# A change to a kernel

A Trainium2 kernel in raw Bass. Each change is traced through the code before it is run; then its result is given, and at the end why.

## The inputs

From the reference program:

~~~python
kernel_name = 'mk_adaln_d1_jaxref_r4_0fc955'
~~~

The reference program's inputs, by name, type and shape:

~~~text
L0_attn_x: float32 [2, 2048, 256]
L0_attn_ln_w: float32 [256]
L0_attn_ln_b: float32 [256]
L0_attn_f_W_in: float32 [1024, 256]
L0_attn_f_W_conv: float32 [512, 4]
L0_attn_f_b_conv: float32 [512]
L0_attn_f_W_x: float32 [48, 512]
L0_attn_f_W_dt: float32 [512, 16]
L0_attn_f_b_dt: float32 [512]
L0_attn_f_A_log: float32 [512, 16]
L0_attn_f_D: float32 [512]
L0_attn_f_W_out: float32 [256, 512]
L0_attn_b_W_in: float32 [1024, 256]
L0_attn_b_W_conv: float32 [512, 4]
L0_attn_b_b_conv: float32 [512]
L0_attn_b_W_x: float32 [48, 512]
L0_attn_b_W_dt: float32 [512, 16]
L0_attn_b_b_dt: float32 [512]
L0_attn_b_A_log: float32 [512, 16]
L0_attn_b_D: float32 [512]
L0_attn_b_W_out: float32 [256, 512]
L0_ffn_gate_w: float32 [8, 256]
L0_ffn_w1: float32 [8, 256, 256]
L0_ffn_b1: float32 [8, 256]
L0_ffn_w2: float32 [8, 256, 256]
L0_ffn_b2: float32 [8, 256]
L0_ffn_w3: float32 [8, 256, 256]
L0_ffn_b3: float32 [8, 256]
L0_ffn_sw1: float32 [512, 256]
L0_ffn_sw2: float32 [512, 256]
L0_ffn_sw3: float32 [256, 512]
L0_c: float32 [2, 256]
L0_wmod: float32 [256, 1536]
~~~

## The kernel

This version passes the check below. Parts that the changes do not touch are left out, as marked.

~~~python
from contextlib import ExitStack
import concourse.bass as bass
from concourse import mybir
ALU = mybir.AluOpType
ACT = mybir.ActivationFunctionType
AX_X = mybir.AxisListType.X
F32 = mybir.dt.float32
U32 = mybir.dt.uint32
I32 = mybir.dt.int32
P = 128
BATCH, SEQ, DM = 2, 2048, 256
DI = 2 * DM
# ... lines 13 to 16 left out
TB = 512
NBLK = BATCH * SEQ // TB
SEG = SEQ // TB
NT = TB // P
KD = DM // P
NC = DI // P
GN = 4
NG = DS // GN
CH = P // GN
UNITS = NC * GN
STEPS = 2 * NBLK
ALL_UNITS = STEPS * UNITS
RING = 6
DBU = 3
NE = 8
EPS = 1e-5
ROWS = 2 * DS
PAIRS = 2 * BATCH * SEQ
TILES = PAIRS // P + NE
T3 = NBLK * NT
UNROLL = 4
FILLS = 9
# ... lines 39 to 60 stand in the diff
    return U + 1 - pool_mults(U)
def pool_mults(U):
    return (U + 1) // GN
def mixer_and_experts(nc, A, out):
    with ExitStack() as top:
        sem = lambda name: top.enter_context(nc.semaphore(name))
        dram = lambda name, shape: nc.dram_tensor(name, shape, F32, kind="Internal").ap()
        xnT_dram = dram("xnT_scratch", (NBLK, P, KD * TB))
# ... lines 69 to 74 stand in the diff
        mod_dram = dram("mod_scratch", (P, BATCH * 4 * DM))
        psum = top.enter_context(nc.psum_tensor("psum", [P, 8, TB], F32))
        keep = lambda name, shape, dt=F32: top.enter_context(nc.sbuf_tensor(name, shape, dt))
        ident = keep("ident", [P, P])
        mix = ExitStack()
        sb2 = lambda name, shape, dt=F32: mix.enter_context(nc.sbuf_tensor(name, shape, dt))
        w_in = sb2("w_in", [P, 2, KD, 2 * DI])
        w_x = sb2("w_x", [P, 2, NC, 48])
        w_dt = sb2("w_dt", [48, DI])
        w_out = sb2("w_out", [P, 2, NC, DM])
        neg_a = sb2("neg_a", [P, 2, UNITS, NG])
        b_conv = sb2("b_conv", [P, 2, NC])
        b_dt = sb2("b_dt", [P, 2, NC])
# ... lines 88 to 108 left out
        xnT_out = sb1("xnT_out", [P, 2, KD, TB])
# ... lines 110 to 114 left out
        xnT = sb2("xnT", [P, 2, KD, TB])
        xc = sb2("xc", [P, 2, NC, TB])
        dt = sb2("dt", [P, NC, TB])
        dtu = sb2("dtu", [P, NC, TB])
        sp_tmp = sb2("sp_tmp", [P, NC, TB])
        t_blk = sp_tmp[:, 0:2, :].rearrange("p a b -> p (a b)")
        x_dbl = sp_tmp[0:48, NC - 1, :]
        xp = sb2("xp", [P, 2, TB + HALO])
        halo = sb2("halo", [P, 2, NC, HALO])
        taps = sb2("taps", [P, 2, TAPS, P])
        sz = sb2("sz", [P, NC, TB])
        b_rep = sb2("b_rep", [P, 2, NG, TB])
        c_rep = sb2("c_rep", [P, 2, NG, TB])
        dt_rep = sb2("dt_rep", [P, 2, GN, TB])
        dtu_rep = sb2("dtu_rep", [P, 1, TB])
        dbu = sb2("dbu", [P, DBU, NG, TB])
        hst = sb2("hst", [P, RING, NG, TB])
        state = sb2("state", [P, 2, UNITS, NG, 1])
        mix.close()
        PS_A, PS_U, PS_Y, PS_P = 0, 4, 5, 6
# ... lines 135 to 156 left out
        h2T_r = sb3("h2T_r", [P, KD, TB])
        h2T_s = sb3("h2T_s", [P, KD, TB])
        g_silu = sb3("g_silu", [P, 2, TB])
# ... lines 160 to 166 left out
        before = sb3("before", [P, P])
# ... lines 168 to 227 left out
        xnT_loaded = [sem("xnT_loaded0"), sem("xnT_loaded1")]
        taps_loaded = [sem("taps_loaded0"), sem("taps_loaded1")]
        bank_full = [sem("bank_full0"), sem("bank_full1")]
        bank_free = [sem("bank_free0"), sem("bank_free1")]
        xp_ready = sem("xp_ready")
        bc_stored = sem("bc_stored")
        b_loaded = sem("b_loaded")
        c_loaded = sem("c_loaded")
        dt_stored = sem("dt_stored")
        dt_loaded = [sem("dt_loaded0"), sem("dt_loaded1")]
        sp_relu = sem("sp_relu")
        sp_exp = sem("sp_exp")
        sp_done = sem("sp_done")
# ... lines 241 to 247 stand in the diff
        scan_done = sem("scan_done")
        prod_done = sem("prod_done")
        state_saved = sem("state_saved")
        chunk_summed = sem("chunk_summed")
        yg_done = sem("yg_done")
        t_loaded = sem("t_loaded")
        t_stored = sem("t_stored")
        zeroed = sem("zeroed")
        fills = sem("fills")
        zeros_set = sem("zeros_set")
        f_gate_loaded = sem("f_gate_loaded")
        f_sw_loaded = sem("f_sw_loaded")
        f_w_loaded = sem("f_w_loaded")
# ... lines 261 to 313 left out
        def wait_apart(eng):
            eng.sem_inc(waited, 1)
        def take_bank(pe, kind, q, index):
            n = BANK_USE[kind, q, index]
# ... lines 318 to 320 left out
        def filled(eng, kind, q, index):
            n = BANK_USE[kind, q, index]
            eng.wait_ge(bank_full[n % 2], n // 2 + 1)
            return PS_P + n % 2, bank_free[n % 2]
        def drained(eng, kind, q, index):
            n = BANK_USE[kind, q, index]
            eng.wait_ge(bank_free[n % 2], n // 2 + 1)
        def mult_ready(eng, U):
            if on_pool(U):
                eng.wait_ge(pool_mult_done, pool_mults(U))
            else:
                eng.wait_ge(vector_mult_done, vector_mults(U))
# ... lines 333 to 335 left out
        def b_ready(eng, U):
            eng.wait_ge(b_loaded, 16 * GN * (U // UNITS + 1))
# ... lines 338 to 355 left out
        def _(sp):
# ... lines 357 to 364 left out
            for dst, name in ((neg_a, "a_log"), (w_in, "w_in"), (w_x, "w_x"), (w_out, "w_out"), (w_dt, "w_dt"),
                              (w_conv, "w_conv"), (b_conv, "b_conv"), (b_dt, "b_dt"), (d_skip, "d_skip")):
# ... lines 367 to 397 left out
            def load_xnT(q):
                if q >= 2:
                    filled(sp, "z", q - 2, 3)
                sp.dma_start(xnT[:, q % 2].rearrange("p k t -> p (k t)"), xnT_dram[block_of(q)]
                             ).then_inc(xnT_loaded[q % 2], 16)
            def load_taps(q, c):
                if NC * q + c >= 2:
                    filled(sp, "conv", *divmod(NC * q + c - 2, NC))
                sp.dma_start(taps[:, c % 2].rearrange("p t m -> p (t m)"), taps_dram[NC * (q % 2) + c]
                             ).then_inc(taps_loaded[c % 2], 16)
            def spread_rows(q):
                drained(sp, "xdbl", q, 0)
                if q >= 2:
                    sp.wait_ge(b_loaded, 16 * GN * (q - 1))
                    sp.wait_ge(c_loaded, 16 * GN * (q - 1))
# ... lines 413 to 416 left out
                if q >= 2:
                    last = UNITS * (q - 1) - 1
# ... lines 419 to 421 left out
                for wide, is_c, loaded in ((b_rep, 0, b_loaded), (c_rep, 1, c_loaded)):
                    for a in range(GN):
                        sp.dma_start(wide[a * CH:(a + 1) * CH, q % 2, :, :],
                                     bc_dram[q % 2, is_c, :, :, a, :].broadcast_to((CH, NG, TB))
                                     ).then_inc(loaded, 16)
            def store_dt(q, c):
                sp.wait_ge(dt_done, NC * q + c + 1)
                if q >= 2:
                    sp.wait_ge(dt_loaded[c % 2], 16 * GN * ((NC * (q - 2) + c) // 2 + 1))
                sp.dma_start(dt_dram[q % 2, c].rearrange("j d t -> (j d) t"), dt[:, c, :]).then_inc(dt_stored, 16)
            def spread_dt(q, c):
                G = NC * q + c
                sp.wait_ge(dt_stored, 16 * (G + 1))
                if G >= 2:
                    sp.wait_ge(exp_done, NG * GN * (G - 1))
# ... lines 437 to 442 stand in the diff
                sp.wait_ge(dt_done, NC * min(q + 1, STEPS - 1) + 2)
                sp.dma_start(t_blk, t_dram[block_of(q)]).then_inc(t_loaded, 16)
            def store_sum(q):
                for b in range(2):
                    drained(sp, "out", q, b)
                sp.dma_start(t_dram[block_of(q)], t_blk).then_inc(t_stored, 16)
            load_xnT(0)
            load_xnT(1)
            for k in range(6):
                load_taps(*divmod(k, NC))
                if k == 3:
                    spread_rows(0)
# ... lines 455 to 460 stand in the diff
                if q + 1 < STEPS:
                    load_taps(q + 1, 2)
# ... lines 463 to 483 stand in the diff
            sp.wait_ge(t_stored, 16 * STEPS)
            meet(sp, 2)
            for dst, name in ((gate, "gate"), (fmod, None)):
                sp.dma_start(dst[:], mod_dram if name is None else A[name]).then_inc(f_gate_loaded, 16)
            def load_block(n, half):
                sp.dma_start(x1[:, rows_of(n), :].rearrange("p t d -> p (t d)"),
                             A["x"][bass.ds(n, 1)].rearrange("k p n -> (k p) n")).then_inc(f_in[half], 16)
                sp.dma_start(tin[:, half].rearrange("p t d -> p (t d)"),
                             t_dram[bass.ds(n, 1)].rearrange("k p n -> (k p) n")).then_inc(f_in[half], 16)
            load_block(0, 0)
            load_block(1, 1)
            for dst, name in ((sw1, "sw1"), (sw2, "sw2"), (sw3, "sw3")):
                sp.dma_start(dst[:], A[name]).then_inc(f_sw_loaded, 16)
# ... lines 497 to 534 left out
        def _(pool):
# ... lines 536 to 542 left out
            for n, away in enumerate(range(-P + CH, P, CH)):
# ... lines 544 to 562 left out
            pool.wait_ge(w_loaded, 16 * 9)
            for D in range(2):
                for c in range(NC):
                    nc.gpsimd.tensor_tensor(
                        taps_out[:, NC * D + c], ident[:].rearrange("p (a m) -> p a m", a=1).broadcast_to((P, TAPS, P)),
                        w_conv[:, D, c, :].rearrange("p (t a) -> p t a", a=1).broadcast_to((P, TAPS, P)),
                        ALU.mult).then_inc(taps_built, 1)
            nc.gpsimd.memset(no_halo[:], 0.0).then_inc(zeroed, 1)
            meet(pool, 1)
            def add_dt(q, c):
                if c == 0:
                    pool.wait_ge(sp_done, q + 1)
                nc.gpsimd.tensor_tensor(dt[:, c, :], dt[:, c, :], sp_tmp[:, c, :], ALU.add).then_inc(dt_done, 1)
# ... lines 576 to 586 stand in the diff
                                        b_rep[:, U // UNITS % 2, :, :], ALU.mult).then_inc(pool_mult_done, 1)
            def weigh(U):
                q = U // UNITS
                if U % UNITS == 0:
                    pool.wait_ge(c_loaded, 16 * GN * (q + 1))
                pool.wait_ge(scan_done, NG * (U + 1))
                pool.wait_ge(state_saved, U + 1)
                h = hst[:, U % RING, :, :]
                nc.gpsimd.tensor_tensor(h, h, c_rep[:, q % 2, :, :], ALU.mult).then_inc(prod_done, 1)
            for c in range(2):
                add_dt(0, c)
# ... lines 598 to 605 stand in the diff
                    add_dt(q, 2)
                if t == 3:
                    step_input(q, 2)
                if t == 4:
# ... lines 610 to 623 stand in the diff
            nc.gpsimd.memset(lower[:], 1.0).then_inc(f_const, 1)
            nc.gpsimd.memset(before[:], 1.0).then_inc(f_const, 1)
            nc.gpsimd.memset(ones[:], 1.0).then_inc(f_const, 1)
            pool.wait_ge(f_const, 4)
            nc.gpsimd.affine_select(out=lower[:], in_=lower[:], compare_op=ALU.is_gt, fill=0.0, base=0,
                                    pattern=[[1, NE], [-1, NE]], channel_multiplier=0).then_inc(f_const, 1)
            nc.gpsimd.affine_select(out=before[:], in_=before[:], compare_op=ALU.is_gt, fill=0.0, base=0,
                                    pattern=[[1, P]], channel_multiplier=-1).then_inc(f_const, 1)
            nc.gpsimd.iota(count_i[:], pattern=[[1, TILES]], base=0, channel_multiplier=0).then_inc(f_count, 1)
            pool.wait_ge(f_count, 1)
            nc.gpsimd.tensor_copy(tile_no[:], count_i[:]).then_inc(f_const, 1)
            pool.wait_ge(f_gate_loaded, 32)
# ... lines 636 to 679 left out
        def _(act):
            act.wait_ge(w_mod_loaded, 16 * 4)
            for k in range(KD):
                for b in range(BATCH):
                    nc.scalar.activation(c_wide[:, k, b, :], cT[:, k, b:b + 1].broadcast_to((P, P)),
                                         ACT.Silu).then_inc(c_ready, 1)
            for b in range(BATCH):
                for j in range(3):
                    act.wait_ge(mod_full, 3 * b + j + 1)
                    nc.scalar.activation(mod[:, b, 2 * j:2 * j + 2, :].rearrange("p a d -> p (a d)"),
                                         psum[:, 3 * b + j, :], ACT.Copy).then_inc(mod_copied, 1)
            for b in range(BATCH):
                act.wait_ge(p1_shift, b + 1)
                with act.Fori(0, SEG * NT) as t:
                    tile = bass.ds(t + b * SEG * NT, 1)
                    nc.scalar.activation(H[:, tile, :].rearrange("p a n -> p (a n)"),
                                         X[:, tile, :].rearrange("p a n -> p (a n)"), ACT.Identity,
                                         scale=rstd[:, 0, tile], bias=shift[:, tile]).then_inc(p1_first, 1)
# ... lines 698 to 700 left out
            for D in range(2):
                for c in range(NC):
                    nc.scalar.activation(diag_d[:, D, c, :], ident[:], ACT.Copy, scale=d_skip[:, D, c:c + 1]
                                         ).then_inc(diag_done, 1)
            def copy_xnT(k):
                for half in range(2):
                    for kd in range(KD):
# ... lines 708 to 710 left out
                        nc.scalar.activation(xnT_out[:, half, kd, :], psum[:, 2 * half + kd, :], ACT.Identity,
                                             scale=ln_w[:, kd:kd + 1], bias=ln_b[:, kd:kd + 1]
# ... lines 713 to 717 left out
            def copy_xp(q, c):
                k = NC * q + c
                D = q % 2
                before, body, after = ((slice(0, HALO), slice(HALO, HALO + TB), slice(TB - HALO, TB)) if D == 0 else
                                       (slice(TB, TB + HALO), slice(0, TB), slice(0, HALO)))
                if k >= 2:
                    filled(act, "conv", *divmod(k - 2, NC))
                if q // 2 % SEG == 0:
                    nc.scalar.activation(xp[:, c % 2, before], no_halo[:], ACT.Copy).then_inc(xp_ready, 1)
                else:
                    act.wait_ge(xp_ready, 3 * (k - 2 * NC + 1))
                    nc.scalar.activation(xp[:, c % 2, before], halo[:, D, c, :], ACT.Copy).then_inc(xp_ready, 1)
                bank, free = filled(act, "x", q, c)
                nc.scalar.activation(xp[:, c % 2, body], psum[:, bank, :], ACT.Copy).then_inc(xp_ready, 1)
# ... lines 732 to 748 stand in the diff
                nc.scalar.activation(x_dbl, psum[0:48, bank, :], ACT.Copy).then_inc(free, 1)
            def softplus(q, c):
                if q > 0:
                    act.wait_ge(dtu_done, NC * (q - 1) + c + 1)
                    act.wait_ge(dt_stored, 16 * (NC * (q - 1) + c + 1))
                if c == 0 and q >= 2:
                    act.wait_ge(t_stored, 16 * (q - 1))
                if c == NC - 1:
                    act.wait_ge(bc_stored, 16 * (q + 1))
                bank, free = filled(act, "dt", q, c)
                nc.scalar.activation(dt[:, c, :], psum[:, bank, :], ACT.Relu,
                                     bias=b_dt[:, q % 2, c:c + 1]).then_inc(sp_relu, 1)
                nc.scalar.activation(sp_tmp[:, c, :], psum[:, bank, :], ACT.Abs,
                                     bias=b_dt[:, q % 2, c:c + 1]).then_inc(free, 1)
                drained(act, "dt", q, c)
                nc.scalar.activation(sp_tmp[:, c, :], sp_tmp[:, c, :], ACT.Exp, scale=-1.0).then_inc(sp_exp, 1)
# ... lines 765 to 776 stand in the diff
                act.wait_ge(scan_done, NG * (U + 1))
                nc.scalar.activation(state[:, q % 2, u, :, :], hst[:, U % RING, :, last:last + 1], ACT.Copy
                                     ).then_inc(state_saved, 1)
            def decay(U, i):
                q, u = divmod(U, UNITS)
                G, j = divmod(U, GN)
                K = NG * U + i
                if j == 0 and i == 0:
                    act.wait_ge(dt_loaded[G % 2], 16 * GN * (G // 2 + 1))
                if K >= 4:
                    act.wait_ge(scan_done, K - 3)
                nc.scalar.activation(psum[:, PS_A + i, :], dt_rep[:, G % 2, j, :], ACT.Exp,
                                     scale=neg_a[:, q % 2, u, i:i + 1]).then_inc(exp_done, 1)
            act.wait_ge(zeroed, 1)
            for pair in range(2):
# ... lines 792 to 805 stand in the diff
                for n in range(NG):
# ... lines 807 to 849 stand in the diff
                for kd in range(KD):
                    act.wait_ge(t_full[kd], use + 1)
                    nc.scalar.activation(dst[:, kd, :], psum[:, kd, :], ACT.Copy).then_inc(t_free[kd], 1)
            def turned_router(n):
                if not (isinstance(n, int) and n == 0):
                    act.wait_ge(f_logits, n)
                copy_turned(h2T_r, turn_router(n))
            def turned_shared(j):
                if not (isinstance(j, int) and j == 0):
                    act.wait_ge(s_u_full, NC * j)
                copy_turned(h2T_s, turn_shared(j))
            def exp_scores(n):
                act.wait_ge(f_shift, n + 1)
                nc.scalar.activation(score[:, rows_of(n), :], score[:, rows_of(n), :], ACT.Exp).then_inc(f_exp, 1)
            def silu_shared(c, j):
# ... lines 865 to 867 left out
                nc.scalar.activation(g_silu[:, c % 2, :], psum[:, 3 + c % 2, :], ACT.Silu).then_inc(s_silu, 1)
# ... lines 869 to 883 left out
            def copy_tile(s, r):
# ... lines 885 to 887 left out
                nc.scalar.activation(xtT[:, r % 2, :], psum[:, r % 2, 0:DM], ACT.Copy).then_inc(xtT_copied, 1)
            def silu_tile(s, r):
# ... lines 890 to 892 left out
                nc.scalar.activation(hs[:, r % 2, :], hx[:, r, 0:DM], ACT.Silu).then_inc(hs_done, 1)
            def copy_hidden(s, r):
# ... lines 895 to 897 left out
                nc.scalar.activation(hsT[:, r % 2, :], psum[:, 4 + r % 2, 0:DM], ACT.Copy).then_inc(hsT_copied, 1)
# ... lines 899 to 912 left out
        def _(dve):
# ... lines 914 to 941 left out
            for n, j in enumerate((2, 5)):
# ... lines 943 to 965 left out
                                            ALU.mult).then_inc(p1_scaled, 1)
            dve.wait_ge(w_loaded, 16 * 9)
            dve.wait_ge(neg_a_done, 1)
            nc.vector.tensor_scalar(neg_a[:], neg_a[:], -1.0, None, ALU.mult).then_inc(w_out_done, 1)
            nc.vector.tensor_scalar(w_out[:], w_out[:], 0.5, None, ALU.mult).then_inc(w_out_done, 1)
            for b in range(BATCH):
                statistics(H, 1, b, h_done)
            for b in range(BATCH):
                dve.wait_ge(p1_rstd, BATCH + b + 1)
                with dve.Fori(0, SEG) as s:
                    for tt in range(NT):
                        normalise(X, H, 1, s * NT + (b * span + tt))
# ... lines 978 to 984 stand in the diff
                    dve.wait_ge(t_loaded, 16 * (q + 1))
                bank, free = filled(dve, "out", q, b)
# ... lines 987 to 993 stand in the diff
                                        psum[:, PS_U:PS_U + 1, :].broadcast_to((P, NG, TB)),
                                        b_rep[:, U // UNITS % 2, :, :], ALU.mult).then_inc(vector_mult_done, 1)
            def scan(U, i):
                q, u = divmod(U, UNITS)
                backward = q % 2 == 1
                if i == 0:
                    mult_ready(dve, U)
                    if U >= RING:
                        dve.wait_ge(chunk_summed, (U - RING) // GN + 1)
                start = 0.0 if q // 2 % SEG == 0 else state[:, q % 2, u, i, :]
                dve.wait_ge(exp_done, NG * U + i + 1)
                nc.vector.tensor_tensor_scan(
                    time_order(hst[:, U % RING, i, :], backward), time_order(psum[:, PS_A + i, :], backward),
                    time_order(dbu[:, U % DBU, i, :], backward), start, ALU.mult, ALU.add).then_inc(scan_done, 1)
            multiply(0)
            for T in range(ALL_UNITS):
                q, t = divmod(T, UNITS)
                if T + 1 < ALL_UNITS and not on_pool(T + 1):
                    multiply(T + 1)
                if t == 4 and q > 0:
# ... lines 1014 to 1026 stand in the diff
            meet(dve, 2)
            def row(n, j, count):
                return fmod[:, bass.ds(n // SEG, 1), j:j + 1, :].rearrange(
                    "p a b d -> p (a b) d").broadcast_to((P, count, DM))
            def norm_statistics(n, k, half):
                dve.wait_ge(f_in[half], 32 * k + 32)
                block_x1 = x1[:, rows_of(n), :]
                nc.vector.tensor_tensor(tin[:, half], tin[:, half], row(n, 0, NT), ALU.mult).then_inc(f_x1, 1)
                dve.wait_ge(f_x1, 2 * n + 1)
                nc.vector.tensor_tensor(block_x1, block_x1, tin[:, half], ALU.add).then_inc(f_x1, 1)
                dve.wait_ge(f_x1, 2 * n + 2)
                for tt in range(NT):
                    nc.vector.bn_stats(fstats[:, tt, :], x1[:, bass.ds(n * NT + tt, 1), :].rearrange(
# ... lines 1040 to 1157 left out
            def scale_tokens(m):
                k, i = divmod(m, NBLK)
# ... lines 1160 to 1240 left out
        def _(pe):
            pe.wait_ge(c_ready, 4)
            for b in range(BATCH):
                for j in range(3):
                    for k in range(KD):
                        ins = nc.tensor.matmul(psum[:, 3 * b + j, :], c_wide[:, k, b, :],
                                               w_mod[:, k, j * TB:(j + 1) * TB], start=(k == 0), stop=(k == KD - 1))
# ... lines 1248 to 1264 left out
            def project_x(q, c):
                if c == 0:
                    pe.wait_ge(xnT_loaded[q % 2], 16 * (q // 2 + 1))
                bank, full = take_bank(pe, "x", q, c)
                for k in range(KD):
                    ins = nc.tensor.matmul(psum[:, bank, :], w_in[:, q % 2, k, c * P:(c + 1) * P],
                                           xnT[:, q % 2, k, :], start=(k == 0), stop=(k == KD - 1))
                ins.then_inc(full, 1)
            def project_z(q, c):
                bank, full = take_bank(pe, "z", q, c)
                for k in range(KD):
                    ins = nc.tensor.matmul(psum[:, bank, :], w_in[:, q % 2, k, DI + c * P:DI + (c + 1) * P],
                                           xnT[:, q % 2, k, :], start=(k == 0), stop=(k == KD - 1))
                ins.then_inc(full, 1)
            def convolve(q, c):
# ... lines 1280 to 1282 left out
                bank, full = take_bank(pe, "conv", q, c)
                for j in range(TAPS):
                    at = j if q % 2 == 0 else HALO - j
                    ins = nc.tensor.matmul(psum[:, bank, :], taps[:, c % 2, j, :], xp[:, c % 2, at:at + TB],
                                           start=(j == 0), stop=(j == TAPS - 1))
                ins.then_inc(full, 1)
            def project_out(q, b):
                if b == 0:
                    pe.wait_ge(yg_done, NC * (q + 1))
                bank, full = take_bank(pe, "out", q, b)
                for half in range(2):
                    tok = slice((2 * b + half) * P, (2 * b + half + 1) * P)
                    for c in range(NC):
                        ins = nc.tensor.matmul(psum[:, bank, half * DM:(half + 1) * DM],
                                               sz[:, c, tok], w_out[:, q % 2, c, :],
# ... lines 1298 to 1305 stand in the diff
                                           start=(c == 0), stop=(c == NC - 1))
                ins.then_inc(full, 1)
            def project_dt(q, c):
                if c == 0:
                    drained(pe, "xdbl", q, 0)
                bank, full = take_bank(pe, "dt", q, c)
                rows = slice(ROWS, ROWS + DR) if q % 2 == 0 else slice(0, DR)
                nc.tensor.matmul(psum[:, bank, :], w_dt[rows, c * P:(c + 1) * P], x_dbl[rows, :],
                                 start=True, stop=True).then_inc(full, 1)
# ... lines 1315 to 1328 stand in the diff
            def sum_chunk(G):
                q, c = divmod(G, NC)
                if G > 0:
                    pe.wait_ge(yg_done, G)
                nc.tensor.matmul(psum[:, PS_Y, :], diag_d[:, q % 2, c, :], xc[:, q % 2, c, :], start=True, stop=False)
                pe.wait_ge(prod_done, GN * (G + 1))
                for i in range(NG):
                    for j in range(GN):
                        ins = nc.tensor.matmul(psum[CH * j:CH * (j + 1), PS_Y, :], same[:, 0:CH],
                                               hst[:, (GN * G + j) % RING, i, :], start=False, stop=(i == NG - 1))
                ins.then_inc(chunk_summed, 1)
            pe.wait_ge(w_out_done, 2)
            pe.wait_ge(diag_done, 2 * NC)
            pe.wait_ge(same_set, 8)
            for pair in range(2):
                for c in (2 * pair, 2 * pair + 1):
                    project_x(0, c)
                for c in (2 * pair, 2 * pair + 1):
                    convolve(0, c)
            project_xdbl(0)
            for c in range(NC):
                project_dt(0, c)
# ... lines 1351 to 1363 stand in the diff
                        convolve(q + 1, 1)
                    if t == 2:
                        project_x(q + 1, 2)
                        project_x(q + 1, 3)
                if t == 3 and q > 0:
# ... lines 1369 to 1381 stand in the diff
                    if t == 7:
                        convolve(q + 1, 3)
                    if t == 8:
                        project_xdbl(q + 1)
# ... lines 1386 to 1394 stand in the diff
                        project_x(q + 2, 1)
                    if t == 15:
                        convolve(q + 2, 0)
            sum_chunk(ALL_UNITS // GN - 1)
            for b in range(2):
                project_out(STEPS - 1, b)
            meet(pe, 2)
            def turn(i, use):
                for kd in range(KD):
                    if use > 0:
                        pe.wait_ge(t_free[kd], use)
                    for tt in range(NT):
                        ins = nc.tensor.transpose(psum[:, kd, tt * P:(tt + 1) * P],
# ... lines 1408 to 1423 left out
            def shared_hidden(c, j):
                for bank, w, free, full in ((3, sw1, s_silu, s_g_full), (5, sw2, s_u, s_u_full)):
                    if NC * j + c > 1:
                        pe.wait_ge(free, NC * j + c - 1)
                    for k in range(KD):
                        ins = nc.tensor.matmul(psum[:, bank + c % 2, :], w[:, k, c * P:(c + 1) * P], h2T_s[:, k, :],
# ... lines 1430 to 1533 left out
def states_on_partitions(w):
    w = w.reshape(NC * GN, CH, NG, GN)
    return w.transpose(3, 1, 0, 2).reshape(P, UNITS, NG)
def lay_out(inputs):
    import numpy as np
    a = {k.replace("L0_", ""): np.asarray(v) for k, v in inputs.items()}
    both = lambda name: (a["attn_f_" + name], a["attn_b_" + name])
    stack = lambda parts: np.stack(parts, axis=1)
    out = {
        "x": a["attn_x"].reshape(NBLK, NT, P, DM).transpose(0, 2, 1, 3).reshape(NBLK, P, NT * DM),
        "cT": on_partitions(a["c"].T),
# ... lines 1545 to 1547 left out
        "w_in": stack([on_partitions(w.T) for w in both("W_in")]),
        "w_x": stack([on_partitions(w.T) for w in (np.concatenate([both("W_x")[0][DR:], both("W_x")[0][:DR]]),
                                                   both("W_x")[1])]),
        "w_dt": np.concatenate([both("W_dt")[1].T, np.zeros((DR, DI), np.float32), both("W_dt")[0].T]),
        "w_out": stack([on_partitions(w.T) for w in both("W_out")]),
        "a_log": stack([states_on_partitions(w) for w in both("A_log")]),
        "w_conv": stack([on_partitions(w) for w in both("W_conv")]),
        "b_conv": stack([on_partitions(w) for w in both("b_conv")]),
        "b_dt": stack([on_partitions(w) for w in both("b_dt")]),
        "d_skip": stack([on_partitions(w) for w in both("D")]),
        "gate": on_partitions(a["ffn_gate_w"].T),
        "sw1": on_partitions(a["ffn_sw1"].T),
        "sw2": on_partitions(a["ffn_sw2"].T),
        "sw3": on_partitions(a["ffn_sw3"].T),
    }
    w = {n: stack([on_partitions(w.T) for w in a["ffn_w" + n]]) for n in "123"}
# ... lines 1564 to 1581 left out
~~~

## The check

Each version is built for the chip and then run in the instruction-level simulator with its race detector on. The run must end, and the outputs must be finite and agree with the reference within bounds. A version can fail by a data race, a semaphore race, a deadlock, NaN or inf, wrong values, a read of memory that it has not written, or a refusal by the build. The simulator fills memory that was never written with NaN and refuses most reads of bytes that still belong to an earlier tile.

## Change 1, to the kernel above

~~~diff
--- before.py
+++ after.py
@@ -39,22 +39,27 @@
 ROUTE = 8
 EARLY = NBLK // 2 - 1
 MIDDLE = 2 * EARLY
+XP_AT = [(14, 2), (15, 0), (3, 0), (3, 2)]
+CONV_AT = [(2, 0), (2, 1), (7, 0), (7, 3)]
+SILU_X_AT = (8, 0)
+Z_AT = [(4, 2), (4, 3), (5, 0), (5, 1)]
+SILU_Z_AT = (5, 3)
+XDBL_AT = (9, 1)
+DT_AT = [(10, 1), (10, 3), (11, 1), (11, 3)]
+LOG_AT = (12, 3)
 def bank_uses():
     uses = [("x", 0, 0), ("x", 0, 1), ("conv", 0, 0), ("conv", 0, 1), ("x", 0, 2), ("x", 0, 3),
             ("conv", 0, 2), ("conv", 0, 3), ("xdbl", 0, 0)] + [("dt", 0, c) for c in range(NC)]
     uses += [("x", 1, 0), ("x", 1, 1), ("conv", 1, 0)]
     for q in range(STEPS):
-        uses += [("conv", q + 1, 1), ("x", q + 1, 2), ("x", q + 1, 3), ("out", q - 1, 0), ("out", q - 1, 1),
-                 ("z", q, 0), ("z", q, 1), ("conv", q + 1, 2), ("conv", q + 1, 3), ("xdbl", q + 1, 0)]
+        uses += [("conv", q + 1, 1), ("x", q + 1, 2), ("x", q + 1, 3), ("out", q - 1, 0), ("out", q - 1, 1)]
+        uses += [("z", q, c) for c in range(NC)]
+        uses += [("conv", q + 1, 2), ("conv", q + 1, 3), ("xdbl", q + 1, 0)]
         uses += [("dt", q + 1, c) for c in range(NC)]
-        uses += [("z", q, 2), ("z", q, 3), ("x", q + 2, 0), ("x", q + 2, 1), ("conv", q + 2, 0)]
+        uses += [("x", q + 2, 0), ("x", q + 2, 1), ("conv", q + 2, 0)]
     uses += [("out", STEPS - 1, 0), ("out", STEPS - 1, 1)]
     return {use: n for n, use in enumerate(u for u in uses if 0 <= u[1] < STEPS)}
 BANK_USE = bank_uses()
-def rep_order():
-    order = [3, 0, 1, 2]
-    return {GN * g + u: GN * g + n for g in range(ALL_UNITS // GN) for n, u in enumerate(order)}
-REP_NO = rep_order()
 def on_pool(U):
     return U % GN == GN - 1
 def vector_mults(U):
@@ -69,6 +74,7 @@
         t_dram = dram("t_scratch", (NBLK, P, NT * DM))
         bc_dram = dram("bc_scratch", (2, 2, 1, NG, GN, TB))
         dt_dram = dram("dt_scratch", (2, NC, GN, CH, TB))
+        dtu_dram = dram("dtu_scratch", (2, CH, TB))
         taps_dram = dram("taps_scratch", (2 * NC, P, TAPS * P))
         slot_dram = dram("slot_scratch", (TILES * P, DM))
         yslot_dram = dram("yslot_scratch", (TILES * P, DM))
@@ -241,7 +247,12 @@
         dt_done = sem("dt_done")
         dtu_done = sem("dtu_done")
         u_full = sem("u_full")
-        dtu_copied = sem("dtu_copied")
+        dtu_stored = sem("dtu_stored")
+        dtu_loaded = sem("dtu_loaded")
+        conv_copied = sem("conv_copied")
+        xc_done = sem("xc_done")
+        z_copied = sem("z_copied")
+        sz_done = sem("sz_done")
         pool_mult_done = sem("pool_mult_done")
         vector_mult_done = sem("vector_mult_done")
         exp_done = sem("exp_done")
@@ -437,6 +448,17 @@
                 for a in range(GN):
                     sp.dma_start(dt_rep[a * CH:(a + 1) * CH, c % 2, :, :],
                                  dt_dram[q % 2, c].rearrange("j d t -> d j t")).then_inc(dt_loaded[c % 2], 16)
+            def spread_dtu(q, c):
+                G = NC * q + c
+                sp.wait_ge(dtu_done, G + 1)
+                if G >= 2:
+                    sp.wait_ge(dtu_loaded, 16 * GN * (G - 1))
+                sp.dma_start(dtu_dram[G % 2], dtu[P - CH:P, c, :]).then_inc(dtu_stored, 16)
+                sp.wait_ge(dtu_stored, 16 * (G + 1))
+                if G > 0:
+                    sp.wait_ge(pool_mult_done, G)
+                for a in range(GN):
+                    sp.dma_start(dtu_rep[a * CH:(a + 1) * CH, 0, :], dtu_dram[G % 2]).then_inc(dtu_loaded, 16)
             def load_sum(q):
                 if q > 0:
                     sp.wait_ge(t_stored, 16 * q)
@@ -455,6 +477,7 @@
                     store_dt(0, 0)
                     spread_dt(0, 0)
                     store_dt(0, 1)
+                    spread_dtu(0, 0)
             for q in range(STEPS):
                 spread_dt(q, 1)
                 store_dt(q, 2)
@@ -463,21 +486,25 @@
                     load_taps(q + 1, 3)
                 if q > 0:
                     load_sum(q - 1)
+                spread_dtu(q, 1)
                 spread_dt(q, 2)
                 store_dt(q, 3)
                 if q > 0:
                     store_sum(q - 1)
                 if q + 2 < STEPS:
+                    load_xnT(q + 2)
+                spread_dtu(q, 2)
+                spread_dt(q, 3)
+                if q + 2 < STEPS:
                     load_taps(q + 2, 0)
                     load_taps(q + 2, 1)
-                spread_dt(q, 3)
                 if q + 1 < STEPS:
                     spread_rows(q + 1)
-                if q + 2 < STEPS:
-                    load_xnT(q + 2)
+                spread_dtu(q, 3)
                 if q + 1 < STEPS:
                     store_dt(q + 1, 0)
                     spread_dt(q + 1, 0)
+                    spread_dtu(q + 1, 0)
                     store_dt(q + 1, 1)
             load_sum(STEPS - 1)
             store_sum(STEPS - 1)
@@ -576,11 +603,12 @@
             def step_input(q, c):
                 pool.wait_ge(dt_done, NC * q + c + 1)
                 if q > 0:
-                    pool.wait_ge(u_full, GN * (NC * (q - 1) + c + 1))
+                    pool.wait_ge(u_full, vector_mults(UNITS * (q - 1) + GN * c + 2))
+                    pool.wait_ge(dtu_stored, 16 * (NC * (q - 1) + c + 1))
                 nc.gpsimd.tensor_tensor(dtu[:, c, :], dt[:, c, :], xc[:, q % 2, c, :], ALU.mult).then_inc(dtu_done, 1)
             def multiply(U):
                 n = pool_mults(U)
-                pool.wait_ge(dtu_copied, n)
+                pool.wait_ge(dtu_loaded, 16 * GN * n)
                 b_ready(pool, U)
                 dbu_free(pool, U)
                 nc.gpsimd.tensor_tensor(dbu[:, U % DBU, :, :], dtu_rep[:].broadcast_to((P, NG, TB)),
@@ -598,8 +626,12 @@
                 step_input(0, c)
             for T in range(ALL_UNITS):
                 q, t = divmod(T, UNITS)
+                ahead = q + 1 < STEPS
                 if t % GN == 1:
                     multiply(T + 2)
+                if t == 13 and ahead:
+                    add_dt(q + 1, 0)
+                    step_input(q + 1, 0)
                 if T > 0:
                     weigh(T - 1)
                 if t == 0:
@@ -610,14 +642,9 @@
                     add_dt(q, 3)
                 if t == 7:
                     step_input(q, 3)
-                if q + 1 < STEPS:
-                    if t == 12:
-                        add_dt(q + 1, 0)
-                        step_input(q + 1, 0)
-                    if t == 14:
-                        add_dt(q + 1, 1)
-                    if t == 15:
-                        step_input(q + 1, 1)
+                if t == 15 and ahead:
+                    add_dt(q + 1, 1)
+                    step_input(q + 1, 1)
             weigh(ALL_UNITS - 1)
             meet(pool, 2)
             nc.gpsimd.memset(minus_half3[:], -0.5).then_inc(f_const, 1)
@@ -732,17 +759,25 @@
                 act.wait_ge(xp_ready, 3 * k + 2)
                 nc.scalar.activation(halo[:, D, c, :], xp[:, c % 2, body][:, after], ACT.Copy).then_inc(xp_ready, 1)
                 act.sem_inc(free, 1)
-            def silu_z(q, c):
-                if q > 0:
+            def copy_z(q, c):
+                if c == 0 and q > 0:
                     filled(act, "out", q - 1, 1)
                 bank, free = filled(act, "z", q, c)
-                nc.scalar.activation(sz[:, c, :], psum[:, bank, :], ACT.Silu).then_inc(free, 1)
-            def silu_xc(q, c):
+                nc.scalar.activation(sz[:, c, :], psum[:, bank, :], ACT.Copy).then_inc(z_copied, 1)
+                act.sem_inc(free, 1)
+            def silu_z(q):
+                act.wait_ge(z_copied, NC * (q + 1))
+                nc.scalar.activation(sz[:], sz[:], ACT.Silu).then_inc(sz_done, 1)
+            def copy_conv(q, c):
                 if c == 0 and q >= 2:
                     act.wait_ge(chunk_summed, NC * (q - 1))
                 bank, free = filled(act, "conv", q, c)
-                nc.scalar.activation(xc[:, q % 2, c, :], psum[:, bank, :], ACT.Silu,
-                                     bias=b_conv[:, q % 2, c:c + 1]).then_inc(free, 1)
+                nc.scalar.activation(xc[:, q % 2, c, :], psum[:, bank, :], ACT.Identity,
+                                     bias=b_conv[:, q % 2, c:c + 1]).then_inc(conv_copied, 1)
+                act.sem_inc(free, 1)
+            def silu_xc(q):
+                act.wait_ge(conv_copied, NC * (q + 1))
+                nc.scalar.activation(xc[:, q % 2], xc[:, q % 2], ACT.Silu).then_inc(xc_done, 1)
             def copy_x_dbl(q):
                 act.wait_ge(dt_done, NC * q)
                 bank, free = filled(act, "xdbl", q, 0)
@@ -765,12 +800,6 @@
             def softplus_log(q):
                 act.wait_ge(sp_exp, NC * (q + 1))
                 nc.scalar.activation(sp_tmp[:], sp_tmp[:], ACT.Ln, bias=1.0).then_inc(sp_done, 1)
-            def copy_input(U):
-                n = pool_mults(U)
-                act.wait_ge(u_full, REP_NO[U] + 1)
-                if n > 1:
-                    act.wait_ge(pool_mult_done, n - 1)
-                nc.scalar.activation(dtu_rep[:, 0, :], psum[:, PS_U, :], ACT.Copy).then_inc(dtu_copied, 1)
             def save_state(U):
                 q, u = divmod(U, UNITS)
                 last = TB - 1 if q % 2 == 0 else 0
@@ -792,14 +821,14 @@
                 for c in (2 * pair, 2 * pair + 1):
                     copy_xp(0, c)
                 for c in (2 * pair, 2 * pair + 1):
-                    silu_xc(0, c)
+                    copy_conv(0, c)
+            silu_xc(0)
             copy_x_dbl(0)
             for c in range(NC):
                 softplus(0, c)
             softplus_log(0)
             for c in range(2):
                 copy_xp(1, c)
-            copy_input(GN - 1)
             for T in range(ALL_UNITS):
                 q, t = divmod(T, UNITS)
                 ahead = q + 1 < STEPS
@@ -807,43 +836,25 @@
                     if n == 3 and T > 0:
                         save_state(T - 1)
                     decay(T, n)
+                    if (t, n) in Z_AT:
+                        copy_z(q, Z_AT.index((t, n)))
+                    if (t, n) == SILU_Z_AT:
+                        silu_z(q)
                     if ahead:
-                        if (t, n) == (2, 1):
-                            silu_xc(q + 1, 0)
-                            silu_xc(q + 1, 1)
-                        if (t, n) == (3, 0):
-                            copy_xp(q + 1, 2)
-                        if (t, n) == (3, 2):
-                            copy_xp(q + 1, 3)
-                    if (t, n) == (5, 1):
-                        silu_z(q, 0)
-                        silu_z(q, 1)
-                    if ahead:
-                        if (t, n) == (8, 0):
-                            silu_xc(q + 1, 2)
-                            silu_xc(q + 1, 3)
-                        if (t, n) == (9, 0):
+                        if (t, n) in CONV_AT:
+                            copy_conv(q + 1, CONV_AT.index((t, n)))
+                        if (t, n) == SILU_X_AT:
+                            silu_xc(q + 1)
+                        if (t, n) in XP_AT[2:]:
+                            copy_xp(q + 1, XP_AT.index((t, n)))
+                        if (t, n) == XDBL_AT:
                             copy_x_dbl(q + 1)
-                        if (t, n) == (10, 1):
-                            softplus(q + 1, 0)
-                        if (t, n) == (10, 2):
-                            softplus(q + 1, 1)
-                        if (t, n) == (11, 0):
-                            softplus(q + 1, 2)
-                        if (t, n) == (11, 1):
-                            softplus(q + 1, 3)
-                        if (t, n) == (11, 3):
+                        if (t, n) in DT_AT:
+                            softplus(q + 1, DT_AT.index((t, n)))
+                        if (t, n) == LOG_AT:
                             softplus_log(q + 1)
-                    if (t, n) == (12, 1):
-                        silu_z(q, 2)
-                        silu_z(q, 3)
-                    if t % GN == 2 and n == 0 and T + 5 < ALL_UNITS:
-                        copy_input(T + 5)
-                    if q + 2 < STEPS:
-                        if (t, n) == (14, 2):
-                            copy_xp(q + 2, 0)
-                        if (t, n) == (15, 0):
-                            copy_xp(q + 2, 1)
+                    if q + 2 < STEPS and (t, n) in XP_AT[:2]:
+                        copy_xp(q + 2, XP_AT.index((t, n)))
             save_state(ALL_UNITS - 1)
             meet(act, 2)
             def copy_turned(dst, use):
@@ -978,7 +989,7 @@
             meet(dve, 1)
             def gate_y(q, c):
                 dve.wait_ge(chunk_summed, NC * q + c + 1)
-                drained(dve, "z", q, c)
+                dve.wait_ge(sz_done, q + 1)
                 nc.vector.tensor_tensor(sz[:, c, :], psum[:, PS_Y, :], sz[:, c, :], ALU.mult).then_inc(yg_done, 1)
             def add_out(q, b):
                 if b == 0:
@@ -987,7 +998,7 @@
                 dst = t_blk[:, b * TB:(b + 1) * TB]
                 nc.vector.tensor_tensor(dst, dst, psum[:, bank, :], ALU.add).then_inc(free, 1)
             def multiply(U):
-                dve.wait_ge(u_full, REP_NO[U] + 1)
+                dve.wait_ge(u_full, vector_mults(U))
                 b_ready(dve, U)
                 dbu_free(dve, U)
                 nc.vector.tensor_tensor(dbu[:, U % DBU, :, :],
@@ -1014,13 +1025,10 @@
                     add_out(q - 1, 0)
                 for i in range(NG):
                     scan(T, i)
-                    if i == 1:
-                        if t % GN == 2 and t > 2:
-                            gate_y(q, t // GN - 1)
-                        if t == 2 and q > 0:
-                            gate_y(q - 1, NC - 1)
-                        if t == 4 and q > 0:
-                            add_out(q - 1, 1)
+                    if t == 4 and q > 0 and i == 1:
+                        add_out(q - 1, 1)
+                if t % GN == 2 and T > GN:
+                    gate_y(*divmod(T // GN - 1, NC))
             gate_y(STEPS - 1, NC - 1)
             for b in range(2):
                 add_out(STEPS - 1, b)
@@ -1298,8 +1306,7 @@
                                                start=(c == 0), stop=(c == NC - 1))
                 ins.then_inc(full, 1)
             def project_xdbl(q):
-                for c in (NC - 2, NC - 1):
-                    drained(pe, "conv", q, c)
+                pe.wait_ge(xc_done, q + 1)
                 bank, full = take_bank(pe, "xdbl", q, 0)
                 for c in range(NC):
                     ins = nc.tensor.matmul(psum[0:48, bank, :], w_x[:, q % 2, c, :], xc[:, q % 2, c, :],
@@ -1315,14 +1322,10 @@
             def spread_input(U):
                 G, j = divmod(U, GN)
                 c = G % NC
-                if on_pool(U):
+                if j == 0:
                     pe.wait_ge(dtu_done, G + 1)
-                    if G > 0:
-                        pe.wait_ge(vector_mult_done, vector_mults(GN * G - 2))
-                elif j == 0:
-                    pe.wait_ge(dtu_copied, G + 1)
-                else:
-                    pe.wait_ge(vector_mult_done, vector_mults(U - 1))
+                if U > 0:
+                    pe.wait_ge(vector_mult_done, vector_mults(U) - 1)
                 part = slice(CH * j, CH * (j + 1))
                 nc.tensor.matmul(psum[:, PS_U, :], same[part, :], dtu[part, c, :], start=True, stop=True
                                  ).then_inc(u_full, 1)
@@ -1351,13 +1354,12 @@
             project_x(1, 0)
             project_x(1, 1)
             convolve(1, 0)
-            spread_input(GN - 1)
             spread_input(0)
             spread_input(1)
             for T in range(ALL_UNITS):
                 q, t = divmod(T, UNITS)
                 ahead = q + 1 < STEPS
-                if t % GN != 1 and T + 2 < ALL_UNITS:
+                if T + 2 < ALL_UNITS and not on_pool(T + 2):
                     spread_input(T + 2)
                 if ahead:
                     if t == 0:
@@ -1369,13 +1371,10 @@
                     for b in range(2):
                         project_out(q - 1, b)
                 if t == 4:
-                    project_z(q, 0)
-                    project_z(q, 1)
-                if t % GN == 1:
-                    if T > GN:
-                        sum_chunk(T // GN - 1)
-                    if T + 6 < ALL_UNITS:
-                        spread_input(T + 6)
+                    for c in range(NC):
+                        project_z(q, c)
+                if t % GN == 1 and T > GN:
+                    sum_chunk(T // GN - 1)
                 if ahead:
                     if t == 6:
                         convolve(q + 1, 2)
@@ -1386,9 +1385,6 @@
                     if t == 10:
                         for c in range(NC):
                             project_dt(q + 1, c)
-                if t == 11:
-                    project_z(q, 2)
-                    project_z(q, 3)
                 if q + 2 < STEPS:
                     if t == 14:
                         project_x(q + 2, 0)
~~~

### Trace

**Step 1, hunks in order.**
- Constants: placement tuples are added, `bank_uses` puts all four z after out, `REP_NO` goes.
- DRAM: `dtu_scratch` (2, 32, 512) is added.
- Semaphores: `dtu_copied` goes; `dtu_stored`, `dtu_loaded`, `conv_copied`, `xc_done`, `z_copied`, `sz_done` come.
- SP: `spread_dtu` is added, and its calls and `load_xnT` are placed in the loop.
- Pool: the waits of `step_input` and `multiply` change; the `add_dt`/`step_input` calls for q+1 move to t = 13 and 15.
- ACT: `silu_z` and `silu_xc` split into PSUM copies plus one in-place Silu; `copy_input` goes; the schedule changes.
- DVE: `gate_y` waits on `sz_done` and moves after the scans; `multiply` waits on `vector_mults(U)`.
- PE: `project_xdbl` waits on `xc_done`; `spread_input` serves vector units only; z is projected at t = 4.

**Step 2, bank order.** PE issues conv(q+1,1) at t=0, x 2 and 3 at t=2, out at 3, z 0..3 at 4, conv 2 and 3 at 6 and 7, xdbl at 8, dt at 10, x(q+2,0..1) at 14, and conv(q+2,0) at 15. The new `bank_uses` lists exactly that. Prologue and tail also agree.

**Step 3, PS_U counts.** `vector_mults` gives 1, 2, 3 for U = 0, 1, 2 and 4 for U = 4. `spread_input(4)` waits for `vector_mult_done` 3, the mult of U=2, the last reader of PS_U. DVE waits `u_full >= 4`. T+2 = 3, 7, ... is skipped on PE and built on Pool. The last vector unit follows the same formula. The counts agree.

**Step 4, does `dtu_loaded` mix increments?** Four DMAs add 64 per chunk. Loads for G are issued after `pool_mult_done >= G`; mult number G itself waited for `16 * GN * G`. So every load through G-1 has landed before those of G start. The later wait `16 * GN * (G - 1)` is already met by complete loads. `dtu_stored` has one DMA outstanding, because `sp.wait_ge(dtu_stored, 16 * (G + 1))` follows it.

**Step 5, can dtu be overwritten too soon?** `step_input(1,0)` waits `u_full >= vector_mults(2) = 3` and `dtu_stored >= 16`, covering partitions 0..95 read by PE and 96..127 read by the DMA. At q=2, c=3 it waits for unit 30 and for eight stores. The `dtu_rep` overwrite is held by `pool_mult_done`. These accesses are ordered.

**Step 6, does SP block itself?** `spread_dtu(0,0)` needs `dtu_done` 1, from Pool's prologue, which needs softplus for q=0 and only taps 0..3; these were loaded earlier. For q=0: `spread_dtu(0,1)` needs multiply(3) at Pool T=1; `spread_dtu(0,2)` needs multiply(7) at T=5; `spread_dtu(0,3)` needs multiply(11) at T=9, after `spread_rows(1)`, which needs xdbl copied at (9,1). Pool needs the last one at T=13, before `add_dt(1,0)`. `store_dt(1,0)` comes later on SP, so there is no cycle. In a middle q, `store_sum(q-1)` needs DVE t=4 and `load_xnT` needs z 3, both reached before Pool T=9 of that step. The last q skips the ahead calls.

**Step 7, PE against ACT at t = 2..5.** x 2 needs conv 0 freed at (2,0); x 3 needs conv 1 at (2,1). out 0 and 1 need the xp copies at (3,0) and (3,2). z 0 needs DVE's `add_out(q-1,0)`; z 1 needs the one after scan i=1, which decay (4,1) feeds before ACT waits at (4,2). z 2 and z 3 need the copies at (4,2) and (4,3). `spread_input(T+2)` is issued first in each T, so DVE's multiply is not starved. `gate_y` at T=6 needs `sz_done` 1, made at (5,3), and `chunk_summed` 1, made at PE T=5. The scan of T=6 needs the same sum. No cycle appears.

**Step 8, in-place Silu.** `silu_z` waits `z_copied >= NC * (q + 1)`, and `silu_xc` waits `conv_copied` likewise, so all four writes have completed. `copy_z(q,0)` waits for out(q-1,1), the last PE reader of `sz`. `copy_conv(q,0)` waits for the sums of q-2, the last readers of that half of `xc`. Readers wait on `xc_done` or on the dt chain after it. `project_xdbl` is thus sound.

**Step 9, who frees the bank in `copy_z` and `copy_conv`?** The old activation carried `.then_inc(free, 1)`. The new lines are
`nc.scalar.activation(sz[:, c, :], psum[:, bank, :], ACT.Copy).then_inc(z_copied, 1)`
`act.sem_inc(free, 1)`
with no wait between them. Is the bare increment a completion signal? The Trainium skill's PSUM page separates engine instructions from sequencer-only ones, semaphore operations included: the sequencer waits only for dispatch of what came before, so a trailing increment can fire while the engine instruction is in flight.

The older use in `copy_xp` differs. There `act.wait_ge(xp_ready, 3 * k + 2)` waits for the body copy, the PSUM reader, before `act.sem_inc(free, 1)`. Only the halo copy, which touches SBUF, lies between. That protection is absent in the two new functions.

**Step 10, is there a writer behind the early free?** Prologue: uses are x0=0, x1=1, conv0=2, conv1=3, x2=4, x3=5. conv(0,0) and x(0,2) share bank 6. ACT's `copy_conv(0,0)` reads bank 6 and `free` rises at once. PE has `project_x(0,2)` queued behind `take_bank`; the wait inside it is in omitted lines, but `drained` shows that `bank_free` is the release count. With the release not tied to the read, `start=True` into bank 6 can overlap ACT's read of 512 columns. The same holds for z 0 against z 2 at (4,2) and for z 1 against z 3. For conv 2 against xdbl the `xc_done` wait happens to cover it. `z_copied` and `conv_copied` are waited on only by ACT itself, and for conv 0 against x 2, z 0 against z 2 and z 1 against z 3 PE waits on no later ACT compute increment, directly or through another engine, before its write, so for these pairs PE gets no other order.

**Step 11, legality and remaining places.** `dtu_dram[G % 2]` is (32, 512), matching 32-partition slices on both sides. In-place ACT Silu over SBUF is allowed. The `softplus` frees still ride on the Abs activation. The banks of `project_dt` 0 and 1 free at (10,1) and (10,3), which its 2 and 3 wait for; those of 2 and 3 free at (11,1) and (11,3), before PE needs more at t = 14.

**Step 12, weighing.** Counts, queue order and DMA reuse hold. The one fault found is the release of PSUM banks by a bare increment right after the reading activation, which leaves PE's next write unordered with ACT's read, first in the prologue on bank 6. The remaining doubt is whether the builder's `sem_inc` waits for the engine; the printed lines do not show it. The forecast is a data race.

Verdict before the run: it fails with a data race (chance of passing: 36 in 100).

### Result

The version failed with a data race.

~~~text
PsumBankConflict: PSUM bank conflict (core 0): PE WRITE(psum) and the earlier Activation READ(psum) both use PSUM bank 6, partitions 0-31, and nothing orders them: the earlier instruction is Activation instruction #74 and engine PE is only synchronized with Activation instructions through #72.
Prior Instruction I-4120 : ACT Activation wait:S[bank_full0]>=2 out=[dt.float32@xc_set:[[4096, 128], [1, 512]]] in=[dt.float32@psum_set+3072:[[4096, 128], [1, 512]], dt.float32@b_conv_set:[[8, 128], [1, 1]], 1, 0] func=ActivationFunctionType.Identity  update:S[conv_copied]++1
Current Instruction I-14112 :  PE Matmult wait:S[bank_free0]>=2 out=[dt.float32@psum_set+3072:[[4096, 128], [1, 512]]] in=[dt.float32@xnT_set:[[2048, 128], [1, 512]], dt.float32@w_in_set+256:[[4096, 128], [1, 128]]] start_tensor_calc=True stop_tensor_calc=False tile_size=(128, 128) tile_position=(0, 0) 
~~~

## Trying a fix

Steps 9 and 10 found it: Activation #74, the `copy_conv(0, 0)` read that updates `conv_copied`, and the PE matmul of `project_x(0, 2)`, which waits `bank_free0` >= 2, share bank 6. PE is ordered only through #72. `copy_z` has the same slip.

~~~diff
--- before.py
+++ after.py
@@ -765,4 +765,5 @@
                 bank, free = filled(act, "z", q, c)
                 nc.scalar.activation(sz[:, c, :], psum[:, bank, :], ACT.Copy).then_inc(z_copied, 1)
+                act.wait_ge(z_copied, NC * q + c + 1)
                 act.sem_inc(free, 1)
             def silu_z(q):
@@ -775,4 +776,5 @@
                 nc.scalar.activation(xc[:, q % 2, c, :], psum[:, bank, :], ACT.Identity,
                                      bias=b_conv[:, q % 2, c:c + 1]).then_inc(conv_copied, 1)
+                act.wait_ge(conv_copied, NC * q + c + 1)
                 act.sem_inc(free, 1)
             def silu_xc(q):
~~~

Each copy is number `NC * q + c + 1` on its own semaphore, so ACT now releases the bank only after the PSUM read has completed, as `copy_xp` does. The awaited increment comes from the instruction just issued, so no new cycle of engines arises, and the later silu waits keep their counts. The remaining risk is a second race or deadlock in the rearranged DMA and Pool schedule that the early stop hid; the printed counts show none. Chance of passing: 85 in 100.

The patched version passed the check.

The run confirms that both inserted waits together remove the race, and no second fault shows; the patched version was not run on a chip. The wait in `copy_z` was not tested alone. The patch cures the fault: each bank is released after its read has completed. It gives up queuing ACT's next instruction behind a copy in flight. The release could instead ride on the activation, as on the Abs in `softplus`, if the in-place Silu then waits through `drained` for copies 2 and 3, whose release counts also cover copies 0 and 1.

## Why change 1 failed

The deciding rule is from the Trainium skill's PSUM page: a sequencer-only increment may fire while the engine instruction before it is in flight. Before the change, `silu_xc` and `silu_z` attached `.then_inc(free, 1)` to the activation that read PSUM, so the release was its completion. The same page says that two engines on one bank and quadrant at once raise a collision, with wrong reads, so a chip can be harmed too.

The trace in hindsight. The forecast was right. Steps 9 and 10 decided it, and both hold. Step 10 relied on the omitted body of `take_bank`; the printed `wait:S[bank_free0]>=2` shows that the PE write does wait on the release count. Step 12's doubt whether `sem_inc` waits for the engine is settled for the checker: it does not order PE behind the read. The failing run stopped in the prologue, so it tested neither the `copy_z` races of step 10 nor the absence of a deadlock in steps 6 and 7. The patched version ran to the end with the same schedule, which bears out steps 6 and 7; the `copy_z` races were never shown by a run.

To carry over. A separate `sem_inc` does not signal that the engine instruction before it has completed, unless a wait on that completion or an explicit drain stands between them. When a change releases a buffer with one, check that a wait on the last user's completion stands before it, or that the next writer is ordered behind that user in another way, as `xc_done` orders xdbl behind conv 2.
